# Layer-1 projection: interleaving the Vector engine's PSUM evacuation of the value tiles with the split of the query and key parts

A Trainium2 kernel in raw Bass, reviewed for correctness before it was run.

## The reference

~~~python
import numpy as np
import jax
import jax.numpy as jnp
def _softmax(x, axis=-1):
    return jax.nn.softmax(x, axis=axis)
def _gelu(x):
    return jax.nn.gelu(x, approximate=True)
def _silu(x):
    return jax.nn.silu(x)
def _sigmoid(x):
    return jax.nn.sigmoid(x)
def _layernorm(x, axis=-1, eps=1e-05):
    m = jnp.mean(x, axis=axis, keepdims=True)
    v = jnp.var(x, axis=axis, keepdims=True)
    return (x - m) / jnp.sqrt(v + eps)
def _scatter_add(tgt, idx, src, axis=0):
    return tgt.at[idx].add(src)
def _segment_sum(src, seg, n):
    return jax.ops.segment_sum(src, seg, n)
kernel_name = 'mk_seq_postln_d2_jaxref_r8_9fff14'
def setup_inputs(seed: int=0):
    np.random.seed(seed)
    _w = jnp.asarray
    def _L0_attn_setup():
        import jax, jax.numpy as jnp
        import numpy as np
        import math
        B, S, E, H = (2, 256, 128, 16)
        D = E // H
        SCALE = 1.0 / math.sqrt(D)
        key = jax.random.key(seed)
        ks = jax.random.split(key, 5)
        std = 0.02
        return {'q': jax.random.normal(ks[0], (B, S, E), dtype=jnp.float32), 'Wq': jax.random.normal(ks[1], (E, H * D), dtype=jnp.float32) * std, 'Wk': jax.random.normal(ks[2], (E, H * D), dtype=jnp.float32) * std, 'Wv': jax.random.normal(ks[3], (E, H * D), dtype=jnp.float32) * std, 'Wo': jax.random.normal(ks[4], (H * D, E), dtype=jnp.float32) * std, 'gamma': jnp.ones((H,), dtype=jnp.float32)}
    _L0_attn_in = _L0_attn_setup()
    def _L0_ffn_setup():
        import jax, jax.numpy as jnp
        import numpy as np
        H = 128
        I = 88
        E = 64
        TOP_K = 8
        NG = 8
        TOPK_GROUP = 4
        N_SHARED = 2
        ROUTED_SCALE = 2.5
        S_I = I * N_SHARED
        def _route(x, gate_w, gate_bias):
            T = x.shape[0]
            logits = x @ gate_w.T
            scores = jax.nn.sigmoid(logits)
            scores_for_choice = scores + gate_bias[None, :]
            grp = scores_for_choice.reshape(T, NG, E // NG)
            group_scores = jnp.sum(jax.lax.top_k(grp, 2)[0], axis=-1)
            _, gidx = jax.lax.top_k(group_scores, TOPK_GROUP)
            gmask = jnp.zeros((T, NG), dtype=scores.dtype).at[jnp.arange(T)[:, None], gidx].set(1.0)
            emask = jnp.repeat(gmask, E // NG, axis=1)
            masked = jnp.where(emask > 0, scores_for_choice, 0.0)
            _, topk_idx = jax.lax.top_k(masked, TOP_K)
            topk_w = jnp.take_along_axis(scores, topk_idx, axis=1)
            topk_w = topk_w / (jnp.sum(topk_w, axis=-1, keepdims=True) + 1e-20)
            topk_w = topk_w * ROUTED_SCALE
            rw = jnp.zeros((T, E), dtype=scores.dtype).at[jnp.arange(T)[:, None], topk_idx].add(topk_w)
            return rw
        def _mlp(x, gw, uw, dw):
            return jax.nn.silu(x @ gw.T) * (x @ uw.T) @ dw.T
        key = jax.random.key(seed)
        ks = jax.random.split(key, 10)
        sc = 0.02
        return {'hidden_states': jax.random.normal(ks[0], (1, 128, H), dtype=jnp.float32), 'gate_w': sc * jax.random.normal(ks[1], (E, H), dtype=jnp.float32), 'gate_bias': sc * jax.random.normal(ks[2], (E,), dtype=jnp.float32), 'Wg': sc * jax.random.normal(ks[3], (E, I, H), dtype=jnp.float32), 'Wu': sc * jax.random.normal(ks[4], (E, I, H), dtype=jnp.float32), 'Wd': sc * jax.random.normal(ks[5], (E, H, I), dtype=jnp.float32), 'Sg': sc * jax.random.normal(ks[6], (S_I, H), dtype=jnp.float32), 'Su': sc * jax.random.normal(ks[7], (S_I, H), dtype=jnp.float32), 'Sd': sc * jax.random.normal(ks[8], (H, S_I), dtype=jnp.float32)}
    _L0_ffn_in = _L0_ffn_setup()
    def _L1_attn_setup():
        import jax, jax.numpy as jnp
        import numpy as np
        import math
        B, S, D = (4, 256, 128)
        H = 16
        HD = D // H
        DL = 32
        LAMBDA_DECAY = 0.01
        key = jax.random.key(seed)
        ks = jax.random.split(key, 8)
        sc = lambda fan_in: 1.0 / math.sqrt(fan_in)
        return {'x': jax.random.normal(ks[0], (B, S, D), dtype=jnp.float32), 'W_q': jax.random.normal(ks[1], (D, D), dtype=jnp.float32) * sc(D), 'W_k': jax.random.normal(ks[2], (D, D), dtype=jnp.float32) * sc(D), 'W_v': jax.random.normal(ks[3], (D, D), dtype=jnp.float32) * sc(D), 'W_o': jax.random.normal(ks[4], (D, D), dtype=jnp.float32) * sc(D), 'W_down_kv': jax.random.normal(ks[5], (D, DL), dtype=jnp.float32) * sc(D), 'W_up_k': jax.random.normal(ks[6], (DL, D), dtype=jnp.float32) * sc(DL), 'W_up_v': jax.random.normal(ks[7], (DL, D), dtype=jnp.float32) * sc(DL)}
    _L1_attn_in = _L1_attn_setup()
    def _L1_ffn_setup():
        import jax, jax.numpy as jnp
        import numpy as np
        import math
        N_EMBD = 128
        HIDDEN = 4 * N_EMBD
        N_EXPERTS = 8
        TOP_K = 2
        B, T = (4, 256)
        def new_gelu(x):
            c = math.sqrt(2.0 / math.pi)
            return 0.5 * x * (1.0 + jnp.tanh(c * (x + 0.044715 * x * x * x)))
        def _moe_forward(x, Wfc_s, bfc_s, Wproj_s, bproj_s, Wr, Wfc, bfc, Wproj, bproj):
            Bb, Tt, C = x.shape
            xf = x.reshape(Bb * Tt, C)
            N = Bb * Tt
            shared = new_gelu(xf @ Wfc_s + bfc_s) @ Wproj_s + bproj_s
            logits = xf @ Wr
            probs = jax.nn.softmax(logits, axis=-1)
            topk_p, topk_i = jax.lax.top_k(probs, TOP_K)
            topk_p = topk_p / jnp.sum(topk_p, axis=-1, keepdims=True)
            gate = jnp.zeros((N, N_EXPERTS), dtype=xf.dtype)
            gate = gate.at[jnp.arange(N)[:, None], topk_i].add(topk_p)
            routed = jnp.zeros_like(xf)
            for e in range(N_EXPERTS):
                h = new_gelu(xf @ Wfc[e] + bfc[e]) @ Wproj[e] + bproj[e]
                routed = routed + h * gate[:, e:e + 1]
            return (shared + routed).reshape(Bb, Tt, C)
        key = jax.random.key(seed)
        ks = jax.random.split(key, 10)
        s = 0.02
        return {'x': jax.random.normal(ks[0], (B, T, N_EMBD), dtype=jnp.float32), 'Wfc_s': jax.random.normal(ks[1], (N_EMBD, HIDDEN), dtype=jnp.float32) * s, 'bfc_s': jnp.zeros((HIDDEN,), dtype=jnp.float32), 'Wproj_s': jax.random.normal(ks[2], (HIDDEN, N_EMBD), dtype=jnp.float32) * s, 'bproj_s': jnp.zeros((N_EMBD,), dtype=jnp.float32), 'Wr': jax.random.normal(ks[3], (N_EMBD, N_EXPERTS), dtype=jnp.float32) * s, 'Wfc': jax.random.normal(ks[4], (N_EXPERTS, N_EMBD, HIDDEN), dtype=jnp.float32) * s, 'bfc': jnp.zeros((N_EXPERTS, HIDDEN), dtype=jnp.float32), 'Wproj': jax.random.normal(ks[5], (N_EXPERTS, HIDDEN, N_EMBD), dtype=jnp.float32) * s, 'bproj': jnp.zeros((N_EXPERTS, N_EMBD), dtype=jnp.float32)}
    _L1_ffn_in = _L1_ffn_setup()
    _d = {'L0_attn_q': _L0_attn_in['q'], 'L0_attn_Wq': _L0_attn_in['Wq'], 'L0_attn_Wk': _L0_attn_in['Wk'], 'L0_attn_Wv': _L0_attn_in['Wv'], 'L0_attn_Wo': _L0_attn_in['Wo'], 'L0_attn_gamma': _L0_attn_in['gamma'], 'L0_ffn_gate_w': _L0_ffn_in['gate_w'], 'L0_ffn_gate_bias': _L0_ffn_in['gate_bias'], 'L0_ffn_Wg': _L0_ffn_in['Wg'], 'L0_ffn_Wu': _L0_ffn_in['Wu'], 'L0_ffn_Wd': _L0_ffn_in['Wd'], 'L0_ffn_Sg': _L0_ffn_in['Sg'], 'L0_ffn_Su': _L0_ffn_in['Su'], 'L0_ffn_Sd': _L0_ffn_in['Sd'], 'L1_attn_W_q': _L1_attn_in['W_q'], 'L1_attn_W_k': _L1_attn_in['W_k'], 'L1_attn_W_v': _L1_attn_in['W_v'], 'L1_attn_W_o': _L1_attn_in['W_o'], 'L1_attn_W_down_kv': _L1_attn_in['W_down_kv'], 'L1_attn_W_up_k': _L1_attn_in['W_up_k'], 'L1_attn_W_up_v': _L1_attn_in['W_up_v'], 'L1_ffn_Wfc_s': _L1_ffn_in['Wfc_s'], 'L1_ffn_bfc_s': _L1_ffn_in['bfc_s'], 'L1_ffn_Wproj_s': _L1_ffn_in['Wproj_s'], 'L1_ffn_bproj_s': _L1_ffn_in['bproj_s'], 'L1_ffn_Wr': _L1_ffn_in['Wr'], 'L1_ffn_Wfc': _L1_ffn_in['Wfc'], 'L1_ffn_bfc': _L1_ffn_in['bfc'], 'L1_ffn_Wproj': _L1_ffn_in['Wproj'], 'L1_ffn_bproj': _L1_ffn_in['bproj']}
    _x0 = _d['L0_attn_q']
    _d['L0_attn_q'] = jax.random.normal(jax.random.fold_in(jax.random.key(seed), 1), (2, 1024, 128), dtype=_x0.dtype)
    del _x0
    return _d
def reference(L0_attn_q, L0_attn_Wq, L0_attn_Wk, L0_attn_Wv, L0_attn_Wo, L0_attn_gamma, L0_ffn_gate_w, L0_ffn_gate_bias, L0_ffn_Wg, L0_ffn_Wu, L0_ffn_Wd, L0_ffn_Sg, L0_ffn_Su, L0_ffn_Sd, L1_attn_W_q, L1_attn_W_k, L1_attn_W_v, L1_attn_W_o, L1_attn_W_down_kv, L1_attn_W_up_k, L1_attn_W_up_v, L1_ffn_Wfc_s, L1_ffn_bfc_s, L1_ffn_Wproj_s, L1_ffn_bproj_s, L1_ffn_Wr, L1_ffn_Wfc, L1_ffn_bfc, L1_ffn_Wproj, L1_ffn_bproj):
    def _L0_attn_ref(q, Wq, Wk, Wv, Wo, gamma):
        import jax, jax.numpy as jnp
        import numpy as np
        import math
        B, S, E, H = (2, 256, 128, 16)
        D = E // H
        SCALE = 1.0 / math.sqrt(D)
        Bq, Sq, _ = q.shape
        qh = (q @ Wq).reshape(Bq, Sq, H, D).transpose(0, 2, 1, 3)
        kh = (q @ Wk).reshape(Bq, Sq, H, D).transpose(0, 2, 1, 3)
        vh = (q @ Wv).reshape(Bq, Sq, H, D).transpose(0, 2, 1, 3)
        q_norm = jnp.sum(qh * qh, axis=-1, keepdims=True)
        k_norm = jnp.sum(kh * kh, axis=-1, keepdims=True)
        qk = jnp.einsum('bhsd,bhtd->bhst', qh, kh)
        dist = jnp.maximum(q_norm - 2.0 * qk + jnp.swapaxes(k_norm, -2, -1), 0.0)
        scores = jnp.exp(-gamma[None, :, None, None] * SCALE * dist)
        mask = jnp.triu(jnp.ones((Sq, Sq), dtype=bool), k=1)
        scores = jnp.where(mask, scores, 0.0)
        out = jnp.einsum('bhst,bhtd->bhsd', scores, vh)
        out = out.transpose(0, 2, 1, 3).reshape(Bq, Sq, H * D)
        return out @ Wo
    def _L0_ffn_ref(hidden_states, gate_w, gate_bias, Wg, Wu, Wd, Sg, Su, Sd):
        import jax, jax.numpy as jnp
        import numpy as np
        H = 128
        I = 88
        E = 64
        TOP_K = 8
        NG = 8
        TOPK_GROUP = 4
        N_SHARED = 2
        ROUTED_SCALE = 2.5
        S_I = I * N_SHARED
        def _route(x, gate_w, gate_bias):
            T = x.shape[0]
            logits = x @ gate_w.T
            scores = jax.nn.sigmoid(logits)
            scores_for_choice = scores + gate_bias[None, :]
            grp = scores_for_choice.reshape(T, NG, E // NG)
            group_scores = jnp.sum(jax.lax.top_k(grp, 2)[0], axis=-1)
            _, gidx = jax.lax.top_k(group_scores, TOPK_GROUP)
            gmask = jnp.zeros((T, NG), dtype=scores.dtype).at[jnp.arange(T)[:, None], gidx].set(1.0)
            emask = jnp.repeat(gmask, E // NG, axis=1)
            masked = jnp.where(emask > 0, scores_for_choice, 0.0)
            _, topk_idx = jax.lax.top_k(masked, TOP_K)
            topk_w = jnp.take_along_axis(scores, topk_idx, axis=1)
            topk_w = topk_w / (jnp.sum(topk_w, axis=-1, keepdims=True) + 1e-20)
            topk_w = topk_w * ROUTED_SCALE
            rw = jnp.zeros((T, E), dtype=scores.dtype).at[jnp.arange(T)[:, None], topk_idx].add(topk_w)
            return rw
        def _mlp(x, gw, uw, dw):
            return jax.nn.silu(x @ gw.T) * (x @ uw.T) @ dw.T
        B, S, _ = hidden_states.shape
        x = hidden_states.reshape(B * S, H)
        rw = _route(x, gate_w, gate_bias)
        expert_out = jax.vmap(lambda gw_, uw_, dw_: _mlp(x, gw_, uw_, dw_))(Wg, Wu, Wd)
        routed = jnp.einsum('eth,te->th', expert_out, rw)
        shared = _mlp(x, Sg, Su, Sd)
        out = (routed + shared).reshape(B, S, H)
        return out
    def _L1_attn_ref(x, W_q, W_k, W_v, W_o, W_down_kv, W_up_k, W_up_v):
        import jax, jax.numpy as jnp
        import numpy as np
        import math
        B, S, D = (4, 256, 128)
        H = 16
        HD = D // H
        DL = 32
        LAMBDA_DECAY = 0.01
        b, s, d = x.shape
        q = x @ W_q
        k = x @ W_k
        v = x @ W_v
        latent_kv = (k + v) @ W_down_kv
        k_rec = (latent_kv @ W_up_k).reshape(b, s, H, HD).transpose(0, 2, 1, 3)
        v_rec = (latent_kv @ W_up_v).reshape(b, s, H, HD).transpose(0, 2, 1, 3)
        qh = q.reshape(b, s, H, HD).transpose(0, 2, 1, 3)
        scores = jnp.einsum('bhqd,bhkd->bhqk', qh, k_rec) / math.sqrt(d)
        t = jnp.arange(s, dtype=jnp.float32)
        decay = jnp.exp(-LAMBDA_DECAY * jnp.abs(t[:, None] - t[None, :]))
        scores = scores * decay[None, None, :, :]
        attn = jax.nn.softmax(scores, axis=-1)
        out = jnp.einsum('bhqk,bhkd->bhqd', attn, v_rec)
        out = out.transpose(0, 2, 1, 3).reshape(b, s, d)
        return out @ W_o
    def _L1_ffn_ref(x, Wfc_s, bfc_s, Wproj_s, bproj_s, Wr, Wfc, bfc, Wproj, bproj):
        import jax, jax.numpy as jnp
        import numpy as np
        import math
        N_EMBD = 128
        HIDDEN = 4 * N_EMBD
        N_EXPERTS = 8
        TOP_K = 2
        B, T = (4, 256)
        def new_gelu(x):
            c = math.sqrt(2.0 / math.pi)
            return 0.5 * x * (1.0 + jnp.tanh(c * (x + 0.044715 * x * x * x)))
        def _moe_forward(x, Wfc_s, bfc_s, Wproj_s, bproj_s, Wr, Wfc, bfc, Wproj, bproj):
            Bb, Tt, C = x.shape
            xf = x.reshape(Bb * Tt, C)
            N = Bb * Tt
            shared = new_gelu(xf @ Wfc_s + bfc_s) @ Wproj_s + bproj_s
            logits = xf @ Wr
            probs = jax.nn.softmax(logits, axis=-1)
            topk_p, topk_i = jax.lax.top_k(probs, TOP_K)
            topk_p = topk_p / jnp.sum(topk_p, axis=-1, keepdims=True)
            gate = jnp.zeros((N, N_EXPERTS), dtype=xf.dtype)
            gate = gate.at[jnp.arange(N)[:, None], topk_i].add(topk_p)
            routed = jnp.zeros_like(xf)
            for e in range(N_EXPERTS):
                h = new_gelu(xf @ Wfc[e] + bfc[e]) @ Wproj[e] + bproj[e]
                routed = routed + h * gate[:, e:e + 1]
            return (shared + routed).reshape(Bb, Tt, C)
        return _moe_forward(x, Wfc_s, bfc_s, Wproj_s, bproj_s, Wr, Wfc, bfc, Wproj, bproj)
    x = L0_attn_q
    x = _layernorm(x + _L0_attn_ref(x, L0_attn_Wq, L0_attn_Wk, L0_attn_Wv, L0_attn_Wo, L0_attn_gamma), axis=-1)
    x = _layernorm(x + _L0_ffn_ref(x, L0_ffn_gate_w, L0_ffn_gate_bias, L0_ffn_Wg, L0_ffn_Wu, L0_ffn_Wd, L0_ffn_Sg, L0_ffn_Su, L0_ffn_Sd), axis=-1)
    x = _layernorm(x + _L1_attn_ref(x, L1_attn_W_q, L1_attn_W_k, L1_attn_W_v, L1_attn_W_o, L1_attn_W_down_kv, L1_attn_W_up_k, L1_attn_W_up_v), axis=-1)
    x = _layernorm(x + _L1_ffn_ref(x, L1_ffn_Wfc_s, L1_ffn_bfc_s, L1_ffn_Wproj_s, L1_ffn_bproj_s, L1_ffn_Wr, L1_ffn_Wfc, L1_ffn_bfc, L1_ffn_Wproj, L1_ffn_bproj), axis=-1)
    return x
_drawn_inputs = setup_inputs
def setup_inputs(seed=0):
    import zlib
    import numpy as np
    out = dict(_drawn_inputs(seed))
    spreads = {'L0_attn_gamma': (1.0, 0.2),
     'L1_ffn_bfc_s': (0.0, 0.313),
     'L1_ffn_bproj_s': (0.0, 0.1),
     'L1_ffn_bfc': (0.0, 0.476),
     'L1_ffn_bproj': (0.0, 0.1)}
    factors = {'L0_ffn_gate_w': 8.0,
     'L0_ffn_gate_bias': 8.0,
     'L0_ffn_Wg': 8.0,
     'L0_ffn_Wu': 8.0,
     'L0_ffn_Wd': 8.0,
     'L0_ffn_Sg': 6.83,
     'L0_ffn_Su': 6.636,
     'L0_ffn_Sd': 6.44,
     'L1_attn_W_q': 3.129,
     'L1_attn_W_up_k': 3.244}
    for name, (base, spread) in spreads.items():
        noise = np.random.default_rng([zlib.crc32(name.encode()), seed]).standard_normal(out[name].shape)
        drawn = base * np.exp(spread * noise) if base else spread * noise
        out[name] = jnp.asarray(drawn.astype(out[name].dtype))
    for name, factor in factors.items():
        out[name] = (out[name] * factor).astype(out[name].dtype)
    return out
~~~

## The kernel before

This version deadlocked:

~~~text
DeadlockException: Deadlock detected!
simulate(): machine quiescent with 59 timeline(s) still parked — deadlock:
  core 0 I-8504: parked on SemWait { wait: SyncWait { sync_type: semaphore, id: 184, ant_name: Some("p1_part2"), wait_mode: sem_ge_imm, wait_value: Some(6), wait_reg: None }, receive_overhead_ns: 0 }
  core 0 I-8622: parked on DeviceAcquire { device: Engine { engine: PE, component: WAIT_STAGE }, role: OTHER, parts: DeviceParts { mask: 65535, mode: 0 } }
  core 0 I-8622: parked on SemWait { wait: SyncWait { sync_type: semaphore, id: 141, ant_name: Some("v_done"), wait_mode: sem_ge_imm, wait_value: Some(1), wait_reg: None }, receive_overhead_ns: 29 }
  core 0 I-8624: parked on DeviceAcquire { device: Engine { engine: PE, component: WAIT_STAGE }, role: OTHER, parts: DeviceParts { mask: 65535, mode: 0 } }
  core 0 I-8626: parked on DeviceAcquire { device: Engine { engine: PE, component: WAIT_STAGE }, role: OTHER, parts: DeviceParts { mask: 65535, mode: 0 } }
  core 0 I-8628: parked on DeviceAcquire { device: Engine { engine: PE, component: WAIT_STAGE }, role: OTHER, parts: DeviceParts { mask: 65535, mode: 0 } }
  core 0 I-8629: parked on DeviceAcquire { device: Engine { engine: PE, component: WAIT_STAGE }, role: OTHER, parts: DeviceParts { mask: 65535, mode: 0 } }
  core 0 I-8631: parked on DeviceAcquire { device: Engine { engine: PE, component: WAIT_STAGE }, role: OTHER, parts: DeviceParts { mask: 65535, mode: 0 } }
[cut]
~~~

Parts that the change does not touch are left out, as marked.

~~~python
from contextlib import ExitStack
import numpy as np
import concourse.bass as bass
from concourse import mybir
F32 = mybir.dt.float32
F32R = mybir.dt.float32r
BF16 = mybir.dt.bfloat16
ALU = mybir.AluOpType
ACT = mybir.ActivationFunctionType
AX = mybir.AxisListType
B, S, E = 2, 1024, 128
TOK = B * S
P = 128
H, HD = 16, 8
HQ = 4
NQUAD = H // HQ
NIT = B * NQUAD
HP = P // HQ
KB = S // P
GW = 512
NG = TOK // GW
NPART = 3
PAIRS = NPART * NPART * HD
ONES_ROW = 96
EPS = 1e-5
# ... lines 26 to 28 left out
ROUTED_SCALE = 2.5
CH0 = NE0 * I0 // P
SHI = 2 * I0
CHS = -(-SHI // P)
DL = 32
DECAY = 0.01
NE1, HID = 8, 512
CH1 = HID // P
class Sems:
    def __init__(self, nc, ctx):
        self.nc, self.ctx = nc, ctx
    def __call__(self, name):
        return self.ctx.enter_context(self.nc.semaphore(name))
# ... lines 42 to 44 left out
def sbuf(nc, ctx):
    return lambda name, shape, dt: ctx.enter_context(nc.sbuf_tensor(name, shape, dt))
def psum(nc, ctx):
    return lambda name, width=GW: ctx.enter_context(nc.psum_tensor(name, [P, width], F32))
def project_l0(nc, X, wq, wk, headsel, QS, KS, QN, KN):
    ROWS = 32
# ... lines 51 to 146 left out
def attention_l0(nc, x_dram, wv, gamma, QS, KS, QN, KN, OALL):
    NT = len(TILES0)
    RING, LAG = 3, 2
    STEPS = 1 + NT * HQ
    LOADS = (3 + 3 + 2 + 2) * 16
    assert STEPS % RING == 0
    with ExitStack() as ctx:
        sb, pb, sem = sbuf(nc, ctx), psum(nc, ctx), Sems(nc, ctx)
        QP = [sb(f"a0_QP{s}", [P, HQ, S], BF16) for s in range(2)]
        KP = [sb(f"a0_KP{s}", [P, HQ, S], BF16) for s in range(2)]
        XB = [sb(f"a0_XB{s}", [P, S], F32) for s in range(2)]
        WV = [sb(f"a0_WV{s}", [P, P], F32) for s in range(2)]
        V = [sb(f"a0_V{s}", [P, S], F32) for s in range(2)]
        PR = [sb(f"a0_PR{T}", [P, HQ, S], F32) for T in range(NT)]
        gam, ng, lo, hi = (sb(f"a0_{n}", [P, H], F32) for n in ("gam", "ng", "lo", "hi"))
        ring = [pb(f"a0_ring{r}", S) for r in range(RING)]
        OUT = pb("a0_OUT", S)
# ... lines 164 to 175 left out
        with nc.Block() as block:
# ... lines 177 to 215 left out
            def _(pe):
# ... lines 217 to 233 left out
                def weigh(it, T, s, quarter):
# ... lines 235 to 239 left out
                    for kb, c0, w in TILES0[T]:
                        for a, b in pieces(0, w, GW // 2):
# ... lines 242 to 244 left out
                            for j in range(HQ):
                                rows = slice(j * HP, (j + 1) * HP)
                                last = nc.tensor.matmul(OUT[rows, a:b], V[s][:, kb * P + j * HP:kb * P + (j + 1) * HP],
                                                        PR[T][:, j, c0 + a:c0 + b], start=(T == 0 and a % GW == 0),
                                                        stop=(T == NT - 1), skip_group_check=True)
# ... lines 250 to 299 left out
            def _(dve):
                set_slot(dve, nc.vector, 0)
                dve.wait_ge(gamma_loaded, 16)
                nc.vector.tensor_scalar(ng[:], gam[:], -1.0 / float(np.sqrt(HD)), None, ALU.mult).then_inc(gamma_ready, 1)
                nc.vector.tensor_scalar(lo[:], gam[:], 0.0, None, ALU.is_lt).then_inc(gamma_ready, 1)
                dve.wait_ge(gamma_ready, 2)
# ... lines 306 to 331 left out
def add_and_norm(nc, name, X, Y, consts, signals, turn, terms=None, loads=(), out=None, load_ahead=None):
    mean_of = consts["mean_of"]
    TG = GW // P
    with ExitStack() as ctx:
        sb, pb, sem = sbuf(nc, ctx), psum(nc, ctx), Sems(nc, ctx)
        base = turn * NG
        C = [sb(f"{name}_C{g}", [P, GW], F32) for g in range(NG)]
        Q = [sb(f"{name}_Q{g}", [P, GW], F32) for g in range(NG)]
# ... lines 340 to 428 left out
NT_TOK = TOK // P
def route_l0(nc, X, gate_w, gate_bias, earlier, consts, routing):
    with ExitStack() as ctx:
        sb, pb, sem = sbuf(nc, ctx), psum(nc, ctx), Sems(nc, ctx)
        W = sb("r0_W", [P, NE0], F32)
# ... lines 434 to 443 left out
        RT = sb("r0_RT", [NE0, TOK], F32)
# ... lines 445 to 521 left out
def experts_l0(nc, X, Y, routing, w_chunks):
    NW = 3
    NH = 4
    LAG = 3
    NSH = CHS * NG
    NCH = CHS + CH0
    N = NCH * NG
    ON_POOL = (3,)
# ... lines 530 to 537 left out
    with ExitStack() as ctx:
        sb, pb, sem = sbuf(nc, ctx), psum(nc, ctx), Sems(nc, ctx)
        XH, XL = sb("e0_XH", [P, TOK], F32R), sb("e0_XL", [P, TOK], F32R)
        RAW = [sb(f"e0_RAW{s}", [P, 3, P], F32) for s in range(NW)]
        WH = [sb(f"e0_WH{s}", [P, 3, P], F32R) for s in range(NW)]
        WL = [sb(f"e0_WL{s}", [P, 3, P], F32R) for s in range(NW)]
        ROUTE = [sb(f"e0_ROUTE{s}", [P, TOK], F32) for s in range(NW)]
        SG = [sb(f"e0_SG{s}", [P, GW], F32) for s in range(2)]
        T = [sb(f"e0_T{s}", [P, GW], F32) for s in range(2)]
        HT = [sb(f"e0_H{s}", [P, GW], F32) for s in range(NH)]
        HH = [sb(f"e0_HH{s}", [P, GW], F32R) for s in range(NH)]
        HL = [sb(f"e0_HL{s}", [P, GW], F32R) for s in range(NH)]
# ... lines 550 to 599 left out
                    for g in ON_POOL:
                        low(c * NG + g)
            @block.tensor
            def _(pe):
                def product(ps, s, i, g):
                    nc.tensor.matmul(ps[:], WH[s][:, i, :], XH[:, grp(g)], start=True, stop=False)
                    nc.tensor.matmul(ps[:], WH[s][:, i, :], XL[:, grp(g)], start=False, stop=False)
                    return nc.tensor.matmul(ps[:], WL[s][:, i, :], XH[:, grp(g)], start=False, stop=True)
                def down(n):
                    s, g = n // NG % NW, n % NG
                    if g in ON_POOL:
                        pe.wait_ge(low_pool, low_on_pool(n))
                    else:
                        pe.wait_ge(low_dve, n + 1 - low_on_pool(n))
                    for i, (w, h) in enumerate(((WH, HH), (WL, HH), (WH, HL))):
                        last = nc.tensor.matmul(acc[g][:], w[s][:, 2, :], h[n % NH][:], start=(n < NG and i == 0), stop=True,
                                                skip_group_check=True)
                    last.then_inc(down_done, 1)
                pe.wait_ge(x_split, 2)
                for n in range(N):
                    s, g = n // NG % NW, n % NG
                    if g == 0:
                        pe.wait_ge(w_split[s], n // NG // NW * 2 + 2)
                    if n >= 2:
                        pe.wait_ge(silu_done, n - 1)
                    product(psG[n % 2], s, 0, g).then_inc(gate_ready, 1)
                    if n >= 2:
                        pe.wait_ge(mul_done, n - 1)
                    product(psU[n % 2], s, 1, g).then_inc(up_ready, 1)
                    if n >= LAG:
                        down(n - LAG)
                for n in range(N - LAG, N):
                    down(n)
            @block.scalar
            def _(act):
                def silu(n):
                    act.wait_ge(gate_ready, n + 1)
                    if n >= 2:
                        act.wait_ge(mul_done, n - 1)
                    nc.scalar.activation(SG[n % 2][:], psG[n % 2][:], ACT.Silu).then_inc(silu_done, 1)
                def high(n):
                    act.wait_ge(h_ready, n + 1)
                    if n >= NH:
                        act.wait_ge(down_done, n - NH + 1)
                    nc.scalar.activation(HH[n % NH][:], HT[n % NH][:], ACT.Copy).then_inc(high_done, 1)
                for n in range(N):
                    silu(n)
                    if n:
                        high(n - 1)
                high(N - 1)
            @block.vector
            def _(dve):
                nc.vector.tensor_copy(XH[:], X[:]).then_inc(x_split, 1)
                dve.wait_ge(x_split, 1)
                nc.vector.tensor_tensor(XL[:], X[:], XH[:].bitcast(F32), ALU.subtract).then_inc(x_split, 1)
                def low(n):
                    if n % NG in ON_POOL:
                        return
                    dve.wait_ge(high_done, n + 1)
                    nc.vector.tensor_tensor(HL[n % NH][:], HT[n % NH][:], HH[n % NH][:].bitcast(F32), ALU.subtract)\
                        .then_inc(low_dve, 1)
                def h_free(n):
                    if n >= NH:
                        if n % NG in ON_POOL:
                            dve.wait_ge(low_pool, low_on_pool(n - NH))
                        else:
                            dve.wait_ge(low_dve, n - NH + 1 - low_on_pool(n - NH))
                for n in range(N):
                    c, g = n // NG, n % NG
                    dve.wait_ge(up_ready, n + 1)
                    dve.wait_ge(silu_done, n + 1)
                    if n < NSH:
                        h_free(n)
                        nc.vector.tensor_tensor(HT[n % NH][:], SG[n % 2][:], psU[n % 2][:], ALU.mult).then_inc(h_ready, 1)
                        dve.wait_ge(h_ready, n + 1)
                        dve.sem_inc(mul_done, 1)
                        if n:
                            low(n - 1)
                        continue
                    nc.vector.tensor_tensor(T[n % 2][:], SG[n % 2][:], psU[n % 2][:], ALU.mult).then_inc(mul_done, 1)
                    low(n - 1)
                    dve.wait_ge(mul_done, n + 1)
                    h_free(n)
                    if g == 0:
                        dve.wait_ge(route_loaded[c % NW], route_count(c))
                    nc.vector.tensor_tensor(HT[n % NH][:], T[n % 2][:], ROUTE[c % NW][:, grp(g)], ALU.mult).then_inc(h_ready, 1)
                low(N - 1)
                dve.wait_ge(down_done, N)
                for g in range(NG):
                    nc.vector.tensor_tensor(Y[:, grp(g)], X[:, grp(g)], acc[g][:], ALU.add).then_inc(y_done, 1)
                dve.wait_ge(y_done, NG)
def project_l1(nc, X, t, mp, QS, KS):
    NV = 4
    STORES = (3, 3, 5, 5)
    with ExitStack() as ctx:
        sb, pb, sem = sbuf(nc, ctx), psum(nc, ctx), Sems(nc, ctx)
        W, WV, DEC, V = t["W"], t["WV"], t["DEC"], t["V"]
        loaded, dec_loaded, stored, v_set, v_done = (t[n] for n in ("loaded", "dec_loaded", "stored", "v_set", "v_done"))
        kv, lat = sb("p1_kv", [P, TOK], F32), sb("p1_lat", [DL, TOK], F32)
        val, rest = sb("p1_val", [P, NV, 2, GW], F32), sb("p1_rest", [P, NV, 2, GW], F32)
        part = sb("p1_part", [P, NV, NPART, TOK], BF16)
        psQ, psKV, psK = ([pb(f"p1_{n}{s}") for s in range(2)] for n in ("psQ", "psKV", "psK"))
        psL, psV = pb("p1_psL"), pb("p1_psV")
        q_ready, kv_ready, kv_read, lat_ready, lat_read, k_ready, v_ready, val_done, rest_done, part1, part2, part3 = (
            sem(f"p1_{n}") for n in ("q_ready", "kv_ready", "kv_read", "lat_ready", "lat_read", "k_ready", "v_ready",
                                     "val_done", "rest_done", "part1", "part2", "part3"))
        def grp(g):
            return slice(g * GW, (g + 1) * GW)
        with nc.Block() as block:
            @block.sync
            def _(sp):
                for g in range(NG):
                    for w in range(NV):
                        dst = (QS if w < 2 else KS)[w % 2]
                        for i, written in enumerate((part1, part2, part3)):
                            sp.wait_ge(written, g * NV + w + 1)
                            for at in range(i, STORES[w], NPART):
                                sp.dma_start(dst[:, at, :, grp(g)], part[:, w, i, grp(g)]).then_inc(stored, 16)
                sp.wait_ge(stored, S // GW * sum(STORES) * 16)
                mp.load_q(sp, 0)
                sp.wait_ge(stored, NG * sum(STORES) * 16)
            @block.tensor
            def _(pe):
                pe.wait_ge(loaded, 16 * (len(W) + 1))
                def first(g):
                    xg = X[:, grp(g)]
                    if g >= 2:
                        pe.wait_ge(kv_read, g - 1)
                    nc.tensor.matmul(psKV[g % 2][:], W["wk"][:], xg, start=True, stop=False)
                    nc.tensor.matmul(psKV[g % 2][:], W["wv"][:], xg, start=False, stop=True).then_inc(kv_ready, 1)
                    if g >= 2:
                        pe.wait_ge(val_done, (g - 2) * NV + 2)
                    nc.tensor.matmul(psQ[g % 2][:], W["wq"][:], xg, start=True, stop=True).then_inc(q_ready, 1)
                def values(g):
                    for n in range(g * GW // P, (g + 1) * GW // P):
                        if n:
                            pe.wait_ge(v_done, n)
                        nc.tensor.matmul(psV[:], lat[:, n * P:(n + 1) * P], WV[:].rearrange("e q n -> e (q n)"),
                                         start=True, stop=True).then_inc(v_ready, 1)
                first(0)
                for g in range(NG):
                    if g + 1 < NG:
                        first(g + 1)
                    pe.wait_ge(kv_read, g + 1)
                    if g >= 1:
                        pe.wait_ge(lat_read, g)
                    nc.tensor.matmul(psL[0:DL, :], W["down"][:], kv[:, grp(g)], start=True, stop=True).then_inc(lat_ready, 1)
                    pe.wait_ge(lat_read, g + 1)
                    if g >= 2:
                        pe.wait_ge(val_done, (g - 1) * NV)
                    nc.tensor.matmul(psK[g % 2][:], W["upk"][:], lat[:, grp(g)], start=True, stop=True).then_inc(k_ready, 1)
                    if g:
                        values(g - 1)
                values(NG - 1)
            @block.scalar
            def _(act):
                def copy_kv(g):
                    act.wait_ge(kv_ready, g + 1)
                    nc.scalar.activation(kv[:, grp(g)], psKV[g % 2][:], ACT.Copy).then_inc(kv_read, 1)
                def copy_lat(g):
                    act.wait_ge(lat_ready, g + 1)
                    nc.scalar.activation(lat[:, grp(g)], psL[0:DL, :], ACT.Copy).then_inc(lat_read, 1)
                def first_part(g, w):
                    act.wait_ge(val_done, g * NV + w + 1)
                    nc.scalar.activation(part[:, w, 0, grp(g)], val[:, w, g % 2], ACT.Copy).then_inc(part1, 1)
                def second_part(g, w):
                    act.wait_ge(rest_done, g * NV + w + 1)
                    nc.scalar.activation(part[:, w, 1, grp(g)], rest[:, w, g % 2], ACT.Copy).then_inc(part2, 1)
                copy_kv(0)
                for g in range(NG):
                    if g == 0:
                        first_part(g, 0)
                        copy_lat(g)
                    else:
                        first_part(g, 0)
                    if g + 1 < NG:
                        copy_kv(g + 1)
                    first_part(g, 1)
                    second_part(g, 0)
                    first_part(g, 2)
                    if g + 1 < NG:
                        copy_lat(g + 1)
                    second_part(g, 1)
                    first_part(g, 3)
                    second_part(g, 2)
                    second_part(g, 3)
                act.wait_ge(stored, S // GW * sum(STORES) * 16)
                mp.load_k(act, 0)
            @block.vector
            def _(dve):
                def keep_values(g):
                    for n in range(g * GW // P, (g + 1) * GW // P):
                        dve.wait_ge(v_ready, n + 1)
                        nc.vector.tensor_copy(V[:, n].rearrange("p (a c) -> p a c", c=HP)[:, :, 0:HD],
                                              psV[:].rearrange("p (a c) -> p a c", c=HP)[:, :, 0:HD]).then_inc(v_done, 1)
                dve.wait_ge(v_set, 2)
                dve.wait_ge(dec_loaded, 16)
                for g in range(NG):
                    pos = slice((g % 2) * GW, (g % 2 + 1) * GW)
                    for w in range(NV + 1):
                        if w < NV:
                            if w % 2 == 0:
                                dve.wait_ge(k_ready if w else q_ready, g + 1)
                            src = (psQ if w < 2 else psK)[g % 2]
                            nc.vector.tensor_tensor(val[:, w, g % 2], src[:], DEC[:, w, pos], ALU.mult).then_inc(val_done, 1)
                        if w:
                            dve.wait_ge(part1, g * NV + w)
                            if g >= 2:
                                dve.wait_ge(part3, (g - 2) * NV + w)
                            nc.vector.tensor_tensor(rest[:, w - 1, g % 2], val[:, w - 1, g % 2], part[:, w - 1, 0, grp(g)],
                                                    ALU.subtract).then_inc(rest_done, 1)
                    if g:
                        keep_values(g - 1)
                keep_values(NG - 1)
            @block.gpsimd
            def _(pool):
                nc.gpsimd.memset(V[:], 0.0).then_inc(v_set, 1)
                pool.wait_ge(v_set, 1)
                nc.gpsimd.memset(V[:].rearrange("p n (a c) -> p (n a) c", c=HP)[:, :, HD:HD + 1], 1.0).then_inc(v_set, 1)
                for g in range(NG):
                    for w in range(NV):
                        pool.wait_ge(part2, g * NV + w + 1)
                        nc.gpsimd.tensor_tensor(part[:, w, 2, grp(g)], rest[:, w, g % 2], part[:, w, 1, grp(g)],
                                                ALU.subtract).then_inc(part3, 1)
NHALF = 2 * NIT
MROWS = 32
def ahead_l1_attention(nc, ctx, a):
    sb, sem = sbuf(nc, ctx), Sems(nc, ctx)
    return dict(
        W={n: sb(f"p1_{n}", list(a[n].shape), F32) for n in ("wq", "wk", "wv", "down", "upk")},
        WV=sb("p1_WV", [DL, NQUAD, P], F32), DEC=sb("p1_DEC", [P, 4, S], F32), COR=sb("a1_COR", [P, 2 * S - P], F32),
        ID=sb("a1_ID", [P, P], BF16), V=sb("a1_V", [P, B * KB, NQUAD * P], F32),
        loaded=sem("p1_loaded"), dec_loaded=sem("p1_dec_loaded"), cor_loaded=sem("cor_loaded"), stored=sem("p1_stored"),
        v_set=sem("v_set"), v_done=sem("v_done"))
def load_ahead_l1_attention(sp, t, a):
    for n, w in t["W"].items():
        sp.dma_start(w[:], a[n]).then_inc(t["loaded"], 16)
    sp.dma_start(t["WV"][:], a["upv"].rearrange("q e n -> e q n")).then_inc(t["loaded"], 16)
    sp.dma_start(t["DEC"][:], a["decays"].partition_broadcast(P)).then_inc(t["dec_loaded"], 16)
    sp.dma_start(t["COR"][:], a["correct"]).then_inc(t["cor_loaded"], 16)
    sp.dma_start(t["ID"][:], a["ident16"]).then_inc(t["cor_loaded"], 16)
class MaxPacks:
    Q_LOADS, K_LOADS = 16 * 16, 24 * 16
    def __init__(self, nc, ctx, QS, KS):
        sb, sem = sbuf(nc, ctx), Sems(nc, ctx)
        self.QS, self.KS = QS, KS
        self.Q = [sb(f"a1_QM{s}", [P, 2, 2, S], BF16) for s in range(2)]
        self.K = [sb(f"a1_KM{s}", [P, 2, 2, GW], BF16) for s in range(2)]
        self.q_loaded = [sem(f"qm_loaded{s}") for s in range(2)]
        self.k_loaded = [sem(f"km_loaded{s}") for s in range(2)]
    def load_q(self, eng, it):
        b, q, s = it // NQUAD, it % NQUAD, it % 2
        for a in range(2):
            for g in range(4):
                heads = slice(q * HQ + g // 2, q * HQ + HQ, 2)
                for r in range(2):
                    rows = slice(g * MROWS + r * 16, g * MROWS + r * 16 + 16)
                    eng.dma_start(self.Q[s][rows, a], self.QS[a, heads, 0:2, :, b * S:(b + 1) * S].rearrange("h i d t -> (i d) h t"))\
                        .then_inc(self.q_loaded[s], 16)
    def load_k(self, eng, it):
        b, q, s = it // NQUAD, it % NQUAD, it % 2
        for a in range(2):
            for g in range(4):
                heads = slice(q * HQ + g // 2, q * HQ + HQ, 2)
                tok = slice(b * S + g % 2 * GW, b * S + (g % 2 + 1) * GW)
                r0 = g * MROWS
                eng.dma_start(self.K[s][r0:r0 + 16, a], self.KS[a, heads, 0:2, :, tok].rearrange("h i d t -> (i d) h t"))\
                    .then_inc(self.k_loaded[s], 16)
                for i in range(2):
                    eng.dma_start(self.K[s][r0 + 16 + i * HD:r0 + 24 + i * HD, a], self.KS[a, heads, 1 - i, :, tok].rearrange("h d t -> d h t"))\
                        .then_inc(self.k_loaded[s], 16)
def attention_l1(nc, t, mp, ones16, QS, KS, OD):
    NT = KB + 1
    LAG = 2
    NPR = 3
    NRING = 3
    NTILE = HQ * KB // 2
    NMAX = NHALF * NTILE
    LEAD = NTILE + 6
    NGROUP = NHALF * NT
    UNITS = NT * HQ
    PACK_LOADS = 18 * 16
    def issued(g):
        return min(NMAX, LEAD + -(-NTILE * (g + 1) // NT))
    def turn_group(h):
        return 1 + next(g for g in range(NGROUP) if issued(g) >= NTILE * (h + 1))
    def tiles_until_turn(h):
        return issued(turn_group(h) - 1) if h else NTILE + 2
    turn_slots = [tiles_until_turn(h) + h for h in range(NHALF)]
    def tile_slot(m):
        return m + sum(tiles_until_turn(h) <= m for h in range(NHALF))
    def segments(T, half):
        a, b, cut = half * GW, (half + 1) * GW, T * P
        if cut > a:
            yield a, min(cut, b), T - 1, 0
        if cut < b:
            yield max(cut, a), b, T, 1
    def masks(T, half):
        return [(b, keep) for b, keep in ((T - 1, ALU.is_ge), (T, ALU.is_gt)) if 0 <= b < KB and b // 4 == half]
    def masked_groups(g):
        return sum(len(masks(k % NT, k // NT % 2)) > 0 for k in range(g + 1))
    with ExitStack() as ctx:
        sb, pb, sem = sbuf(nc, ctx), psum(nc, ctx), Sems(nc, ctx)
        QP = [sb(f"a1_QP{s}", [PAIRS + 2, 2, 2, HQ, GW], BF16) for s in range(2)]
        KP = [sb(f"a1_KP{s}", [PAIRS + 2, 2, HQ, S], BF16) for s in range(2)]
        PR = [sb(f"a1_PR{r}", [P, HQ, GW], F32) for r in range(NPR)]
        COR, ID, V = t["COR"], t["ID"], t["V"]
        junk = sb("a1_junk", [P, 2, S], BF16)
        OST = [sb(f"a1_OST{s}", [P, GW], F32) for s in range(2)]
        top = [sb(f"a1_top{s}", [P, NTILE], F32) for s in range(2)]
        neg_part = sb("a1_neg_part", [P, 2, NTILE], BF16)
        MT = sb("a1_MT", [NTILE, 2, P], BF16)
        ring = [pb(f"a1_ring{r}") for r in range(NRING)]
        mring = [pb(f"a1_mring{r}", S) for r in range(2)]
        OUT = pb("a1_OUT")
        pack_loaded = [sem(f"pack_loaded{s}") for s in range(2)]
        ones_loaded, s_filled, s_read, m_filled, m_read, masked, pv_done, out_read, out_stored, neg_done, m_rows = (
            sem(n) for n in ("ones_loaded", "s_filled", "s_read", "m_filled", "m_read", "masked", "pv_done", "out_read", "out_stored",
                             "neg_done", "m_rows"))
        def load_pack(eng, it, a):
            b, q, s = it // NQUAD, it % NQUAD, it % 2
            tok, heads = slice(b * S, (b + 1) * S), slice(q * HQ, (q + 1) * HQ)
            for r in range(NPART):
                rows = slice(r * 24, r * 24 + 24)
                for half in range(2):
                    part = slice(b * S + half * GW, b * S + (half + 1) * GW)
                    eng.dma_start(QP[s][rows, a, half], QS[a, heads, :, :, part].rearrange("h i d t -> (i d) h t"))\
                        .then_inc(pack_loaded[s], 16)
                eng.dma_start(KP[s][rows, a], KS[a, heads, r:r + 3, :, tok].rearrange("h i d t -> (i d) h t"))\
                    .then_inc(pack_loaded[s], 16)
        with nc.Block() as block:
            @block.sync
            def _(sp):
                def max_rows(h):
                    s = h // 2 % 2
                    sp.wait_ge(m_read, turn_slots[h] + 1)
                    for i in range(2):
                        for a in range(2):
                            sp.dma_start(QP[s][PAIRS + i:PAIRS + i + 1, a, h % 2], MT[:, i, :]).then_inc(m_rows, 16)
                def store(h):
                    sp.wait_ge(out_read, h + 1)
                    sp.dma_start(OD[h // 2, :, h % 2 * GW:(h % 2 + 1) * GW], OST[h % 2][:]).then_inc(out_stored, 16)
                sp.wait_ge(mp.q_loaded[0], mp.Q_LOADS)
                sp.wait_ge(mp.k_loaded[0], mp.K_LOADS)
                load_pack(sp, 0, 0)
                load_pack(sp, 0, 1)
                mp.load_q(sp, 1)
                max_rows(0)
                mp.load_k(sp, 1)
                max_rows(1)
                for h in range(NHALF):
                    it = h // 2
                    if h:
                        store(h - 1)
                    if it + 1 < NIT:
                        if h % 2 == 0 and it >= 1:
                            sp.wait_ge(s_read, it * 2 * UNITS)
                        load_pack(sp, it + 1, h % 2)
                    if 0 < h < NHALF - 1:
                        max_rows(h + 1)
                    if h % 2 == 0 and it + 2 < NIT:
                        sp.wait_ge(m_read, tile_slot((h + 2) * NTILE - 1) + 1)
                        mp.load_q(sp, it + 2)
                        mp.load_k(sp, it + 2)
                store(NHALF - 1)
                sp.wait_ge(out_stored, NHALF * 16)
            @block.gpsimd
            def _(pool):
                for g in range(NGROUP):
                    T, half = g % NT, g // NT % 2
                    for j in range(HQ):
                        for n, (b, keep) in enumerate(masks(T, half)):
                            if n == 0:
                                pool.wait_ge(s_read, g * HQ + j + 1)
                            d = PR[g % NPR][:, j, b * P - half * GW:(b + 1) * P - half * GW]
                            step = -1 if b < T else 1
                            last = nc.gpsimd.affine_select(out=d, in_=d, compare_op=keep, fill=0.0, base=0,
                                                           pattern=[[step, P]], channel_multiplier=-step)
                        if masks(T, half):
                            last.then_inc(masked, 1)
            @block.tensor
            def _(pe):
                def slot_free(k):
                    if k >= 2:
                        pe.wait_ge(m_read, k - 1)
                def max_tile(m):
                    h, i, k = m // NTILE, m % NTILE, tile_slot(m)
                    it, s = h // 2, h // 2 % 2
                    row, j = h % 2 * 4 + i // HQ, i % HQ
                    if h % 2 == 0 and i == 0:
                        pe.wait_ge(mp.q_loaded[s], (it // 2 + 1) * mp.Q_LOADS)
                        pe.wait_ge(mp.k_loaded[s], (it // 2 + 1) * mp.K_LOADS)
                    slot_free(k)
                    cut = (row + 1) * P
                    for var in (1, 0):
                        for half in range(2):
                            a, b = (half * GW, min(cut, (half + 1) * GW)) if var else (max(cut, half * GW), (half + 1) * GW)
                            if a < b:
                                rows = slice((2 * (j % 2) + half) * MROWS, (2 * (j % 2) + half + 1) * MROWS)
                                last = nc.tensor.matmul(mring[k % 2][:, a:b], mp.Q[s][rows, var, j // 2, row * P:(row + 1) * P],
                                                        mp.K[s][rows, var, j // 2, a - half * GW:b - half * GW], start=True, stop=True)
                    last.then_inc(m_filled, 1)
                def turn(h):
                    k = turn_slots[h]
# ... lines 1004 to 1030 left out
                def weigh(g):
# ... lines 1032 to 1039 left out
                    for a, b, kb, var in segments(T, h % 2):
                        a, b = a - h % 2 * GW, b - h % 2 * GW
                        for j in range(HQ):
                            last = nc.tensor.matmul(OUT[j * HP:(j + 1) * HP, a:b], V[:, b0 + kb, q * P + j * HP:q * P + (j + 1) * HP],
                                                    PR[g % NPR][:, j, a:b], start=(T == 0), stop=(T == NT - 1), skip_group_check=True)
                    last.then_inc(pv_done, 1)
# ... lines 1046 to 1108 left out
def normalise(nc, OD, OALL, row_of, load_ahead):
    NR = NIT * HQ
    with ExitStack() as ctx:
# ... lines 1112 to 1119 left out
        with nc.Block() as block:
            @block.sync
            def _(sp):
                heads = OD.rearrange("a (j d) s -> (a j) d s", d=HP)
                sp.dma_start(sums[:], heads[:, HD, :]).then_inc(sums_loaded, 16)
                sp.dma_start(pick[:], row_of).then_inc(pick_loaded, 16)
                for it in range(NIT):
# ... lines 1127 to 1151 left out
def ahead_l1(nc, ctx):
    sb, sem = sbuf(nc, ctx), Sems(nc, ctx)
    return dict(
        W=sb("r1_W", [P, NE1], F32), tri=sb("r1_tri", [P, NE1, NE1], F32),
        RAW=[sb(f"e1_RAW{s}", [P, 2, HID], F32) for s in range(2)],
        BF=sb("e1_BF", [P, NX1 * CH1], F32), BP=sb("e1_BP", [P, NX1], F32),
# ... lines 1158 to 1165 left out
def experts_l1(nc, X, Y, t, consts, gates_dram, w_experts):
    SE = NG * CH1
    N = NX1 * SE
    LAG = 3
    NF, NH, ND = 3, 4, 4
    TURN_AT = 28
    LATE = 31
    with ExitStack() as ctx:
# ... lines 1174 to 1180 left out
        GT = sb("r1_GT", [P, GW], F32)
        XH, XL = sb("e1_XH", [P, TOK], F32R), sb("e1_XL", [P, TOK], F32R)
        WH = [sb(f"e1_WH{s}", [P, 2, HID], F32R) for s in range(2)]
        WL = [sb(f"e1_WL{s}", [P, 2, HID], F32R) for s in range(2)]
        GATE = [sb(f"e1_GATE{s}", [P, TOK], F32) for s in range(2)]
        GL = [sb(f"e1_GL{s}", [P, GW], F32) for s in range(4)]
        HH = [sb(f"e1_HH{s}", [P, GW], F32R) for s in range(NH)]
        HL = [sb(f"e1_HL{s}", [P, GW], F32R) for s in range(NH)]
        D = [sb(f"e1_D{s}", [P, GW], F32) for s in range(2)]
# ... lines 1190 to 1391 left out
def build(nc, a, out):
    q0 = nc.dram_tensor("q0_parts", (H, NPART, HD, TOK), BF16).ap()
    k0 = nc.dram_tensor("k0_parts", (H, NPART + 2, HD, TOK), BF16).ap()
    qn0 = nc.dram_tensor("q0_norm_parts", (H, NPART, TOK), BF16).ap()
    kn0 = nc.dram_tensor("k0_norm_parts", (H, NPART, TOK), BF16).ap()
    q1 = nc.dram_tensor("q1_parts", (2, H, NPART, HD, TOK), BF16).ap()
    k1 = nc.dram_tensor("k1_parts", (2, H, NPART + 2, HD, TOK), BF16).ap()
    o1 = nc.dram_tensor("o1_sums", (NIT, P, S), F32).ap()
    gates1 = nc.dram_tensor("gates1", (NE1, TOK), F32).ap()
    routing0 = nc.dram_tensor("routing0", (NE0, TOK), F32).ap()
    with ExitStack() as ctx:
        sb = sbuf(nc, ctx)
        X = sb("X", [P, TOK], F32)
# ... lines 1405 to 1421 left out
        with ExitStack() as part:
            OALL = sbuf(nc, part)("OALL0", [P, NIT, S], F32)
            attention_l0(nc, a["xT"], a["wv0"], a["gamma"], q0, k0, qn0, kn0, OALL)
            Y, WO = sbuf(nc, part)("Y_a0", [P, TOK], F32), sbuf(nc, part)("WO0", [P, NQUAD, P], F32)
# ... lines 1426 to 1428 left out
        with ExitStack() as part:
            Y = sbuf(nc, part)("Y_m0", [P, TOK], F32)
# ... lines 1431 to 1437 left out
        with ExitStack() as moe:
            early = ahead_l1(nc, moe)
            with ExitStack() as part:
                OALL, WO = sbuf(nc, part)("OALL1", [P, NIT, S], F32), sbuf(nc, part)("WO1", [P, NQUAD, P], F32)
                Y = sbuf(nc, part)("Y_a1", [P, TOK], F32)
# ... lines 1443 to 1447 left out
            Y = sbuf(nc, moe)("Y_m1", [P, TOK], F32)
            experts_l1(nc, X, Y, early, consts, gates1, a["w_experts"])
            add_and_norm(nc, "n1m", X, Y, consts, signals, 3, out=out)
def kernel(**inputs):
# ... lines 1452 to 1455 left out
    def by_quad(m):
        o = np.zeros((NQUAD, m.shape[0], HQ, HP), m.dtype)
        o[..., :HD] = m.reshape(m.shape[0], NQUAD, HQ, HD).transpose(1, 0, 2, 3)
        return o.reshape(NQUAD, m.shape[0], P)
    def stacked(routed, shared):
# ... lines 1461 to 1477 left out
    correct[:, S - P:S] = np.exp(-2 * DECAY * np.maximum(col - row, 0))
    den_rows = np.repeat(np.eye(NIT * HQ), HP, 1).astype(np.float32)
    arrays = {
        "xT": w["L0_attn_q"].reshape(TOK, E).T,
        "wq0": w["L0_attn_Wq"], "wk0": w["L0_attn_Wk"], "wv0": by_quad(w["L0_attn_Wv"]),
        "wo0": by_quad(w["L0_attn_Wo"].T).transpose(0, 2, 1), "gamma": w["L0_attn_gamma"],
        "head_sum": np.repeat(np.eye(H, 32), HD, 0).astype(np.float32),
        "gate_w": w["L0_ffn_gate_w"].T, "gate_bias": w["L0_ffn_gate_bias"],
        "earlier": np.tril(np.ones((NGRP, NGRP)), -1).astype(np.float32),
# ... lines 1487 to 1498 left out
    aps = {n[3:]: nc.dram_tensor(n, v.shape, mybir.dt.from_np(v.dtype), kind="ExternalInput").ap() for n, v in arrays.items()}
    out = nc.dram_tensor("out_xT", (P, TOK), F32, kind="ExternalOutput").ap()
# ... lines 1501 to 1504 left out
~~~

## The change

The layer-1 projection computes queries, keys and per-token value tiles in four groups of 512 tokens, while the Vector, Scalar and Pool engines split queries and keys into three bf16 parts. The value products go through the single PSUM bank `psV`, so the Tensor engine can move on only as fast as the Vector engine copies each tile into `V`. The new version copies one value tile of the previous group after each `rest` subtraction of the current group, where the old one copied all four at the end of the group. The four tiles of the last group are copied after the loop.

~~~diff
--- before.py
+++ after.py
@@ -786,13 +786,12 @@
                 act.wait_ge(stored, S // GW * sum(STORES) * 16)
                 mp.load_k(act, 0)
             @block.vector
             def _(dve):
-                def keep_values(g):
-                    for n in range(g * GW // P, (g + 1) * GW // P):
-                        dve.wait_ge(v_ready, n + 1)
-                        nc.vector.tensor_copy(V[:, n].rearrange("p (a c) -> p a c", c=HP)[:, :, 0:HD],
-                                              psV[:].rearrange("p (a c) -> p a c", c=HP)[:, :, 0:HD]).then_inc(v_done, 1)
+                def keep_value(n):
+                    dve.wait_ge(v_ready, n + 1)
+                    nc.vector.tensor_copy(V[:, n].rearrange("p (a c) -> p a c", c=HP)[:, :, 0:HD],
+                                          psV[:].rearrange("p (a c) -> p a c", c=HP)[:, :, 0:HD]).then_inc(v_done, 1)
                 dve.wait_ge(v_set, 2)
                 dve.wait_ge(dec_loaded, 16)
                 for g in range(NG):
                     pos = slice((g % 2) * GW, (g % 2 + 1) * GW)
@@ -807,11 +806,12 @@
                             if g >= 2:
                                 dve.wait_ge(part3, (g - 2) * NV + w)
                             nc.vector.tensor_tensor(rest[:, w - 1, g % 2], val[:, w - 1, g % 2], part[:, w - 1, 0, grp(g)],
                                                     ALU.subtract).then_inc(rest_done, 1)
-                    if g:
-                        keep_values(g - 1)
-                keep_values(NG - 1)
+                            if g:
+                                keep_value((g - 1) * (GW // P) + w - 1)
+                for n in range((NG - 1) * (GW // P), NG * (GW // P)):
+                    keep_value(n)
             @block.gpsimd
             def _(pool):
                 nc.gpsimd.memset(V[:], 0.0).then_inc(v_set, 1)
                 pool.wait_ge(v_set, 1)
~~~

## The check

The check is the build for the chip, then a run in the instruction-level simulator with its race detector on. The run must end, and the outputs must be finite and agree with the reference within bounds. The ways it can end:

A. it passes
B. a data race: two accesses to the same memory (SBUF, PSUM or DRAM) that nothing orders, a PSUM bank conflict among them
C. a semaphore race: a wait that different increments can meet, or an increment or clear that is not ordered with a wait and can change what the wait sees
D. deadlock or hang: instructions wait on each other for ever, whether the build finds the cycle, the simulator stops, or the run times out
E. NaN or inf turns up in an output or on the way
F. wrong values: finite, but they differ from the reference by more than the check allows
G. a read of memory that was never written or still holds another tile's data, or an access out of bounds
H. the build refuses the kernel: no space, an operand or instruction that the hardware rules do not allow, or a check of the builder such as low-precision accumulation
I. the chip stops the program with an error

## The review, before the run

**Old cycle.** In group 1, PE sat in `values(0)` at `pe.wait_ge(v_done, n)` with n = 1. DVE would copy only after all of group 1, which needs `part1 >= 8`. ACT raises that in `first_part(1, 3)`, which comes after `copy_lat(2)`. `copy_lat(2)` needs `lat_ready >= 3`, which PE issues only after `values(0)`. Pool parked on `part2 >= 6` fits this.

**New order, group 1.**
- PE needs `v_done` 1, 2 and 3 to finish `values(0)`; n = 0 has no wait.
- DVE's copies 0, 1 and 2 follow `part1 >= 5, 6, 7`.
- ACT raises those in `first_part(1,0)`, `(1,1)` and `(1,2)`, all before `copy_lat(2)`.
- `copy_kv(2)` lies between them and needs `kv_ready >= 3`. PE gave that in `first(2)`, before `values(0)`.
- PE then runs `first(3)`, which needs `kv_read >= 2` and `val_done >= 6`; both are met. With `kv_read >= 3` and `lat_read >= 2` also met, `lat_ready` becomes 3.
- ACT passes `copy_lat(2)`, then `second_part(1,1)` (`rest_done >= 6`), then `first_part(1,3)` (`val_done >= 8`, already issued at w = 3).
- DVE finishes w = 4 and copies tile 3, for which `v_ready` is 4.

**Group 2.** `values(1)` starts with `v_done >= 4`, which DVE gives at the end of group 1. Its n = 7 needs 7, given by copy 6 after `part1 >= 11`, again ahead of `copy_lat(3)`. `psK` needs `val_done >= 4`. `copy_kv(3)` needs `kv_ready >= 4`, already given by `first(3)`.

**Group 3.** ACT has no `copy_kv` or `copy_lat` left. PE needs `lat_read >= 4` and `val_done >= 8`, then runs `values(2)` against copies 8 to 11. `values(3)` pairs with the tail. The cycle does not come back in a later trip.

**Counts.** `(g - 1) * (GW // P) + w - 1` gives 0–3, 4–7 and 8–11; the tail gives 12–15. There are sixteen `v_done` increments, each tile once and in PE's order.

**psV.** PE rewrites it only after `v_done >= n`. DVE reads it only after `v_ready >= n + 1`. Eight one-bank tensors fill PSUM exactly.

**V.** Pool's two memsets are ordered by `v_set`, and DVE waits for 2. Each copy writes its own `V[:, n]`, columns 0–7 of every 32, so the ones column stays.

**val, rest, part.** `val` is reused two groups later, after `part1` has covered the ACT read. `rest` waits for `part3 >= (g - 2) * NV + w`, which also implies ACT's read. `part`, `kv` and `lat` have no slot reuse.

**PSUM reuse.** `psQ`, `psK`, `psKV` and `psL` are guarded by `val_done`, `kv_read` and `lat_read` with the right counts.

**Tail.** Nothing in this function waits for `v_done >= 16`. The semaphore lives in `t`. The old tail had the same property.

**Layout and numerics.** The copied views and the product are unchanged.

**Least trust.** The weakest place is `sp.wait_ge(stored, S // GW * sum(STORES) * 16)` before `mp.load_q(sp, 0)`, and its twin on ACT. It waits for 512 of 1024 increments, when SP has already issued all 64 stores. The Trainium skill ("DMA: Bandwidth & Descriptors") says completion is not FIFO per issuing engine, so stores of groups 2 and 3 could help meet the count. The loads read the tokens of groups 0 and 1. If the detector does not order DMAs of one queue, this is a data or semaphore race. The old run stopped before reaching it. It looks like a settled design rather than part of this edit.

The rest of layer 1 was also hidden behind the old deadlock. The visible `attention_l1` order (18 tiles before turn 0, loads for pass 1 queued before tile 32 needs them) shows no cycle.

Chances: A 0.62, B 0.13, C 0.08, D 0.07, E 0.01, F 0.05, G 0.02, H 0.01, I 0.01.

Forecast: A

## The result

The version failed with a semaphore race.

~~~text
SemaphoreRace: Activation (I-8751) waits for semaphore $139 p1_stored >= 512, which can be met by SP (I-8468) (incremented it to 16), SP (I-8470) (incremented it to 32), SP (I-8472) (incremented it to 48), SP (I-8474) (incremented it to 64), SP (I-8476) (incremented it to 80), SP (I-8478) (incremented it to 96), SP (I-8480) (incremented it to 112), SP (I-8481) (incremented it to 128), SP (I-8483) (incremented it to 144), SP (I-8484) (incremented it to 160), SP (I-8486) (incremented it to 176), SP (I-8488) (incremented it to 192), SP (I-8489) (incremented it to 208), SP (I-8491) (incremented it to 224), SP (I-8492) (incremented it to 240), SP (I-8494) (incremented it to 256), SP (I-8496) (incremented it to 272), SP (I-8498) (incremented it to 288), SP (I-8500) (incremented it to 304), SP (I-8502) (incremented it to 320), SP (I-8504) (incremented it to 336), SP (I-8506) (incremented it to 352), SP (I-8508) (incremented it to 368), SP (I-8509) (incremented it to 384), SP (I-8511) (incremented it to 400), SP (I-8512) (incremented it to 416), SP (I-8514) (incremented it to 432), SP (I-8516) (incremented it to 448), SP (I-8517) (incremented it to 464), SP (I-8519) (incremented it to 480), SP (I-8520) (incremented it to 496), SP (I-8522) (incremented it to 512) and also by SP (I-8506) ( [cut]
~~~

## The repair

A later version passed the same check. Against the failing version:

~~~diff
--- before.py
+++ after.py
@@ -708,22 +708,22 @@
         with nc.Block() as block:
             @block.sync
             def _(sp):
                 for g in range(NG):
                     for w in range(NV):
                         dst = (QS if w < 2 else KS)[w % 2]
                         for i, written in enumerate((part1, part2, part3)):
                             sp.wait_ge(written, g * NV + w + 1)
                             for at in range(i, STORES[w], NPART):
-                                sp.dma_start(dst[:, at, :, grp(g)], part[:, w, i, grp(g)]).then_inc(stored, 16)
-                sp.wait_ge(stored, S // GW * sum(STORES) * 16)
+                                sp.dma_start(dst[:, at, :, grp(g)], part[:, w, i, grp(g)]).then_inc(stored[g * GW // S], 16)
+                sp.wait_ge(stored[0], S // GW * sum(STORES) * 16)
                 mp.load_q(sp, 0)
-                sp.wait_ge(stored, NG * sum(STORES) * 16)
+                sp.wait_ge(stored[1], S // GW * sum(STORES) * 16)
             @block.tensor
             def _(pe):
                 pe.wait_ge(loaded, 16 * (len(W) + 1))
                 def first(g):
                     xg = X[:, grp(g)]
                     if g >= 2:
                         pe.wait_ge(kv_read, g - 1)
                     nc.tensor.matmul(psKV[g % 2][:], W["wk"][:], xg, start=True, stop=False)
                     nc.tensor.matmul(psKV[g % 2][:], W["wv"][:], xg, start=False, stop=True).then_inc(kv_ready, 1)
@@ -777,19 +777,19 @@
                     first_part(g, 1)
                     second_part(g, 0)
                     first_part(g, 2)
                     if g + 1 < NG:
                         copy_lat(g + 1)
                     second_part(g, 1)
                     first_part(g, 3)
                     second_part(g, 2)
                     second_part(g, 3)
-                act.wait_ge(stored, S // GW * sum(STORES) * 16)
+                act.wait_ge(stored[0], S // GW * sum(STORES) * 16)
                 mp.load_k(act, 0)
             @block.vector
             def _(dve):
                 def keep_value(n):
                     dve.wait_ge(v_ready, n + 1)
                     nc.vector.tensor_copy(V[:, n].rearrange("p (a c) -> p a c", c=HP)[:, :, 0:HD],
                                           psV[:].rearrange("p (a c) -> p a c", c=HP)[:, :, 0:HD]).then_inc(v_done, 1)
                 dve.wait_ge(v_set, 2)
                 dve.wait_ge(dec_loaded, 16)
@@ -823,19 +823,19 @@
                                                 ALU.subtract).then_inc(part3, 1)
 NHALF = 2 * NIT
 MROWS = 32
 def ahead_l1_attention(nc, ctx, a):
     sb, sem = sbuf(nc, ctx), Sems(nc, ctx)
     return dict(
         W={n: sb(f"p1_{n}", list(a[n].shape), F32) for n in ("wq", "wk", "wv", "down", "upk")},
         WV=sb("p1_WV", [DL, NQUAD, P], F32), DEC=sb("p1_DEC", [P, 4, S], F32), COR=sb("a1_COR", [P, 2 * S - P], F32),
         ID=sb("a1_ID", [P, P], BF16), V=sb("a1_V", [P, B * KB, NQUAD * P], F32),
-        loaded=sem("p1_loaded"), dec_loaded=sem("p1_dec_loaded"), cor_loaded=sem("cor_loaded"), stored=sem("p1_stored"),
+        loaded=sem("p1_loaded"), dec_loaded=sem("p1_dec_loaded"), cor_loaded=sem("cor_loaded"), stored=[sem(f"p1_stored{b}") for b in range(B)],
         v_set=sem("v_set"), v_done=sem("v_done"))
 def load_ahead_l1_attention(sp, t, a):
     for n, w in t["W"].items():
         sp.dma_start(w[:], a[n]).then_inc(t["loaded"], 16)
     sp.dma_start(t["WV"][:], a["upv"].rearrange("q e n -> e q n")).then_inc(t["loaded"], 16)
     sp.dma_start(t["DEC"][:], a["decays"].partition_broadcast(P)).then_inc(t["dec_loaded"], 16)
     sp.dma_start(t["COR"][:], a["correct"]).then_inc(t["cor_loaded"], 16)
     sp.dma_start(t["ID"][:], a["ident16"]).then_inc(t["cor_loaded"], 16)
 class MaxPacks:
~~~

## Why

**The fault.** One semaphore, `stored`, counts all 64 stores of the layer-1 query and key parts, and two waits ask for half of the total.

SP raises it with `sp.dma_start(dst[:, at, :, grp(g)], part[:, w, i, grp(g)]).then_inc(stored, 16)`. `STORES = (3, 3, 5, 5)` gives 16 stores per group, so four groups make 64 stores and a final value of 1024. ACT ends with `act.wait_ge(stored, S // GW * sum(STORES) * 16)`, which is 2 × 16 × 16 = 512, and then runs `mp.load_k(act, 0)`. The value 512 is meant to say that groups 0 and 1, the tokens of batch 0, have landed. What it says is that 32 stores' worth of increments have arrived, whichever stores they came from.

**Why other increments can meet it.** SP waits only on `part1`, `part2` and `part3` between stores. Those say that the source is ready, not that an earlier store has finished. `part` has its own columns for every group, so no slot reuse forces a store to land first. When ACT reaches its wait, after `second_part(3, 3)`, it has itself issued every copy that raises `part1` and `part2`, up to 16. Nothing then keeps stores of groups 2 and 3 from being in flight with those of groups 0 and 1, and no wait in the code orders their completions.

**The message.** The printed list runs from 16 to 512 in steps of 16, which is 32 stores. In code order these are the 16 of group 0 and the 16 of group 1, the meeting that was intended. The tool then says "and also by", the second set of increments that the rule forbids. That set is cut off after its first name, I-8506. This is the 22nd of the first list (352 / 16): 16 stores of group 0, three for w = 0 of group 1, three for w = 1.

**The repair.** `stored` becomes `stored=[sem(f"p1_stored{b}") for b in range(B)]`. The store picks `stored[g * GW // S]`, which is 0, 0, 1, 1 over the groups. Each semaphore now gets 32 increments of 16 and ends at 512, so `act.wait_ge(stored[0], ...)` and `sp.wait_ge(stored[0], ...)` ask for the full total. A full total can be met in only one way: every store of batch 0 has landed. That cures the ordering; it does not just quiet the checker. SP's last wait changes from 1024 on the shared semaphore to 512 on `stored[1]`. Together with the earlier wait on `stored[0]` it still covers all 64 stores.

Every line of the repair belongs to this. The `keep_value` interleaving has nothing to do with the race. The shared `stored` and both half-count waits already stood in the version that deadlocked. The new run got past that stop: the store counted to 336 is I-8504, and the list goes on to 512. The repaired version, which keeps `keep_value`, passed.

**Not settled.** The rest of the second set is cut. The message names ACT's wait only; SP's wait before `mp.load_q(sp, 0)` has the same shape, but no printed text reports it. No run shows that a load read stale data.

## On a chip

It can do harm on a chip: `load_k` or `load_q` could fetch `k1_parts` or `q1_parts` before a store of group 0 or 1 has landed, so that the packs `mp.K` or `mp.Q` that `max_tile` multiplies would hold stale data, with no error. This rests on the Trainium skill ("DMA: Bandwidth & Descriptors"), which says that completions are not in order per issuing engine, and that two DMAs in flight on one semaphore were seen on trn2 to let a wait pass with stale data. No chip run of this kernel is shown.

## The review in hindsight

The review named the cause and then forecast A. It quoted the 512-count wait "and its twin on ACT", said that stores of groups 2 and 3 "could help meet the count", and wrote that it would be "a data or semaphore race".

The step that went wrong is "It looks like a settled design rather than part of this edit." That took age as proof, one sentence after noting that "The old run stopped before reaching it." A run that deadlocks does not test the code behind the deadlock.

The condition "If the detector does not order DMAs of one queue" was left open, although the rule it had just cited says that completion is not FIFO. The code closes the rest: SP never waits on `stored` inside its store loop, and 512 is half of 1024. B was also put above C, although a wait that different increments can meet is the definition of C.

A small slip: "Pool parked on part2 >= 6". Pool has such a wait, but the parked I-8504 is listed as SP in the second run. It is the 21st store, group 1, w = 1, i = 1, which waits for that value.

The deadlock trace and the `psV` counts are borne out by the version that passed with `keep_value` unchanged.

## What to carry to other kernels

When several DMAs in flight raise one semaphore, a wait for less than the total says how many increments arrived, not which transfers landed. Compare each wait value on a semaphore that DMAs raise with the sum of all increments that can have been issued by then; if it is smaller and nothing orders the other increments after those it counts, wait for the total or give each batch that is waited for its own semaphore. After a change that removes a deadlock, review the code behind the old stopping point as if it were new, since the run that deadlocked did not reach it.
